# A change to a kernel

A Trainium2 kernel in raw Bass. Each change is traced through the code before it is run; then its result is given, and at the end why.

## The inputs

From the reference program:

~~~python
kernel_name = 'mk_gnn_resnorm_d1_gnn_r8_99b27d'
_drawn_inputs = setup_inputs
def setup_inputs(seed: int=0):
    np.random.seed(seed)
    _w = jnp.asarray
    def _rec_inputs():
        import jax
        import jax.numpy as jnp
        _gk = jax.random.key(seed)
        x = -0.0003713 + 1 * jax.random.normal(jax.random.fold_in(_gk, 1), (6250, 128), jnp.float32)
        _s = jax.random.randint(jax.random.fold_in(_gk, 2), (100000,), 0, 6250, jnp.int32)
        _d = jax.random.randint(jax.random.fold_in(_gk, 3), (100000,), 0, 6250, jnp.int32)
        _loop = jnp.arange(6250, dtype=jnp.int32)
        src = jnp.concatenate([_s, _d, _loop])
        dst = jnp.concatenate([_d, _s, _loop])
        _o = jnp.argsort(dst, stable=True)
        src = src[_o]
        dst = dst[_o]
        edge_attr_128 = 5.93493e-05 + 1.00006 * jax.random.normal(jax.random.fold_in(_gk, 11), (206250, 128), jnp.float32)
        return (x, src, dst, edge_attr_128)
    x, src, dst, edge_attr_128 = _rec_inputs()
    def _L0_gnn_setup():
        import jax, jax.numpy as jnp
        import numpy as np
        N_NODES = 12500
        N_EDGES = 75000
        HIDDEN = 128
        key = jax.random.key(seed)
        ks = jax.random.split(key, 12)
        s = 0.05
        x = jax.random.normal(ks[0], (N_NODES, HIDDEN), dtype=jnp.float32)
        edge_index = jax.random.randint(ks[1], (2, N_EDGES), 0, N_NODES, dtype=jnp.int64)
        edge_features = jax.random.normal(ks[2], (N_EDGES, HIDDEN), dtype=jnp.float32)
        global_feat = jax.random.normal(ks[3], (1, HIDDEN), dtype=jnp.float32)
        W_c = jax.random.normal(ks[4], (3 * HIDDEN, HIDDEN), dtype=jnp.float32) * s
        b_c = jnp.zeros((HIDDEN,), dtype=jnp.float32)
        W1 = jax.random.normal(ks[5], (HIDDEN, HIDDEN), dtype=jnp.float32) * s
        b1 = jnp.zeros((HIDDEN,), dtype=jnp.float32)
        W2 = jax.random.normal(ks[6], (HIDDEN, HIDDEN), dtype=jnp.float32) * s
        b2 = jnp.zeros((HIDDEN,), dtype=jnp.float32)
        W3 = jax.random.normal(ks[7], (HIDDEN, HIDDEN), dtype=jnp.float32) * s
        b3 = jnp.zeros((HIDDEN,), dtype=jnp.float32)
        return {'x': x, 'edge_index': edge_index, 'edge_features': edge_features, 'global_feat': global_feat, 'W_c': W_c, 'b_c': b_c, 'W1': W1, 'b1': b1, 'W2': W2, 'b2': b2, 'W3': W3, 'b3': b3}
    _L0_gnn_all = _L0_gnn_setup()
    _L0_gnn_in = {k: v for k, v in _L0_gnn_all.items() if k in ('global_feat', 'W_c', 'b_c', 'W1', 'b1', 'W2', 'b2', 'W3', 'b3')}
    del _L0_gnn_all
    return {'x': x, 'src': src, 'dst': dst, 'edge_attr_128': edge_attr_128, 'L0_gnn_global_feat': _L0_gnn_in['global_feat'], 'L0_gnn_W_c': _L0_gnn_in['W_c'], 'L0_gnn_b_c': _L0_gnn_in['b_c'], 'L0_gnn_W1': _L0_gnn_in['W1'], 'L0_gnn_b1': _L0_gnn_in['b1'], 'L0_gnn_W2': _L0_gnn_in['W2'], 'L0_gnn_b2': _L0_gnn_in['b2'], 'L0_gnn_W3': _L0_gnn_in['W3'], 'L0_gnn_b3': _L0_gnn_in['b3']}
def setup_inputs(seed=0):
    import zlib
    import numpy as np
    out = dict(_drawn_inputs(seed))
    spreads = {'L0_gnn_b_c': (0.0, 0.8),
     'L0_gnn_b1': (0.0, 0.8),
     'L0_gnn_b2': (0.0, 0.303),
     'L0_gnn_b3': (0.0, 0.1)}
    factors = {}
    for name, (base, spread) in spreads.items():
        noise = np.random.default_rng([zlib.crc32(name.encode()), seed]).standard_normal(out[name].shape)
        drawn = base * np.exp(spread * noise) if base else spread * noise
        out[name] = jnp.asarray(drawn.astype(out[name].dtype))
    for name, factor in factors.items():
        out[name] = (out[name] * factor).astype(out[name].dtype)
    return out
~~~

## The kernel

This version passes the check below. Parts that the changes do not touch are left out, as marked.

~~~python
import concourse.bass as bass
from concourse import mybir
from contextlib import ExitStack
def gnn_bucketed_edge_sum_mlp_layernorm(nc, x, xT, src, feats, glob, W_c, b_c, W1, b1, W2, b2, W3, b3, out):
    fp32, f16, i32 = mybir.dt.float32, mybir.dt.float16, mybir.dt.int32
    ALU = mybir.AluOpType
    ACT = mybir.ActivationFunctionType
    AX = mybir.AxisListType
    P = 128
    N, D = x.shape
    E = src.shape[0]
    TP = 128
    COLS = E // TP
    REST = E - COLS * TP
    TILES = COLS + 1
    ROWS = 3
    TPB = 2
    NBAT = TILES // TPB
    SLOTS = 120
    K = -(-N // P)
# ... lines 21 to 27 stand in the diff
    BLK = ROWS * ROWF
    CB = 4
    XS = 4
    BODY = CB * XS
    RS = 8
    AHEAD = RS + 3
    BODIES = (NBAT - 1) // BODY
    DIRECTS = BODIES - 1
    CHUNKS = -(-NBAT // CB)
    STREAMS = 2 * CB
# ... lines 38 to 48 stand in the diff
    TROWS = QR * P
    TSHIFT = 9
    assert TROWS == 1 << TSHIFT
    STEPS = -(-((E + K * (STREAMS * GAP + TROWS - 1)) // TROWS) // MS) * MS
    SURE = -(-(E + K * STREAMS * GAP) // TROWS)
    MOST = (E + K * (STREAMS * GAP + TROWS - 1)) // TROWS
# ... lines 55 to 61 left out
    assert PIECE << SIZES == TROWS and WRITES == K - 1 and BODIES - 2 == WRITES
    FAR = (SPT * SPARES + 1) * TROWS
    JUNK = (MOST + 2) * TROWS + FAR + STREAMS * SPARE
    DROWS = JUNK + K * (TROWS - PIECE)
    UNIT = 3
    RUNITS = ROWF // UNIT
    assert STEPS - MOST <= END_GAP // QR and SPT * QR * ROWF <= KS * P
    assert ROWF % UNIT == 0 and SLOTS * ROWS + ROWS <= SPARE and DROWS * RUNITS < 1 << 24 and STEPS <= 512
    NP_ = 125
    NT = N // NP_
    assert NP_ * NT == N
# ... lines 73 to 80 left out
    with ctx:
        def sb(name, shape, dt=fp32):
            return ctx.enter_context(nc.sbuf_tensor(name, shape, dt))
        def sem(name):
            return ctx.enter_context(nc.semaphore(name))
# ... lines 86 to 88 left out
        ones16 = sb("ones16", [P, P], f16)
        tri_at16 = sb("tri_at16", [P, ODD + P], f16)
        ident2_16 = sb("ident2_16", [P, 2, K], f16)
# ... lines 92 to 94 left out
        node_no = sb("node_no", [P, P], f16)
        tile_no = sb("tile_no", [P, STEPS], f16)
# ... lines 97 to 103 left out
        differ = sb("differ", [P, P])
        before16 = sb("before16", [P, P], f16)
        zero_col = sb("zero_col", [P, 1])
        arena_words = max(2 * TILES + TILES // 2 + XS * CB * TPB * ROWF + 4 * TPB * ROWS * SLOTS + STREAMS * BLK + 6 * JB + STEPS,
# ... lines 108 to 110 left out
        def carve(words, dt=fp32):
            a = arena[:, at[0]:at[0] + words]
            at[0] += words
            return a if dt == fp32 else a.bitcast(dt)
        ids_i = carve(TILES, i32)
        local1 = carve(TILES)
        key16 = carve(TILES // 2, f16)
        feat = carve(XS * CB * TPB * ROWF).rearrange("p (s t f) -> p s t f", s=XS, f=ROWF)
        plan_at = at[0]
# ... lines 120 to 128 stand in the diff
        at[0] = plan_end
        border = carve(JB)
        count_f = carve(JB)
        incl_f = carve(JB)
        by_list = carve(JB)
        tmp_f = carve(JB)
        whole16 = carve(JB // 2, f16)
        pair16 = carve(HALF // 2, f16)
        starts16 = carve(-(-STEPS // 2), f16)[:, 0:STEPS]
        assert at[0] <= arena_words + 64
        goto16 = sb("goto16", [P, JB], f16)
        first_i = sb("first_i", [P, BODIES], i32)
        first_hi = sb("first_hi", [P, BODIES], f16)
        first_lo = sb("first_lo", [P, BODIES], f16)
        ident128_16 = sb("ident128_16", [P, K], f16)
        direct_at = sb("direct_at", [P, TPB], i32)
        hotc = sb("hotc", [P, 2, CB, TPB, K], f16)
        of_bucket = sb("of_bucket", [P, 3, TILES], f16)
# ... lines 147 to 153 stand in the diff
        gap_at = sb("gap_at", [P, STREAMS], i32)
        diagonal = sb("diagonal", [P, 2, KS])
        tile_ends = sb("tile_ends", [P, 2, KS])
# ... lines 157 to 166 left out
        reach = sb("reach", [P, RS, P], f16)
        index = sb("index", [P, XS, CB], i32)
        sums = sb("sums", [P, KS * P])
# ... lines 170 to 212 left out
        ps = ctx.enter_context(nc.psum_tensor("ps", [P, 8, 512], fp32))
        CNT, BOFF, RISE, SMALL, PAIRS, WINDOW, PACKED = 0, 2, 0, 6, 7, 3, 4
        MOVED, RANK, GOTO = 0, 4, 6
        LIN1, LIN2, LIN3 = 2, 4, 6
        ids_loaded = sem("ids_loaded")
        pads_set = sem("pads_set")
        iota_set = sem("iota_set")
# ... lines 220 to 224 left out
        tables16_set = sem("tables16_set")
        keys_a = sem("keys_a")
        keys_made = sem("keys_made")
# ... lines 228 to 243 stand in the diff
        boff_done = sem("boff_done")
        border_made = sem("border_made")
        boff1_made = sem("boff1_made")
# ... lines 247 to 270 left out
        feats_loaded = [sem(f"feats_loaded{s}") for s in range(XS)]
# ... lines 272 to 287 left out
        scattered = [sem(f"scattered{o}") for o in range(STREAMS)]
# ... lines 289 to 298 left out
        ones_set = sem("ones_set")
# ... lines 300 to 335 left out
        def wait(eng, s, value):
            if not isinstance(value, int) or value > 0:
                eng.wait_ge(s, value)
# ... lines 339 to 342 left out
        def halves(a):
            return [a[:, h * HALF:(h + 1) * HALF] for h in range(2)]
# ... lines 345 to 348 left out
        def _(sp):
            sp.dma_start(ids_i[0:TP, 0:COLS], src_v).then_inc(ids_loaded, 16)
            sp.wait_ge(pads_set, 1)
            sp.dma_start(ids_i[0:REST, COLS:TILES], src[COLS * TP:E].rearrange("(p t) -> p t", t=1))\
              .then_inc(ids_loaded, 16)
# ... lines 354 to 365 left out
            def reload(i, s):
                if s == XS - 1:
                    sp.wait_ge(direct_landed, i * (16 * TPB))
                else:
                    sp.wait_ge(moved, packed(i, (s + 1 - XS) * CB))
# ... lines 371 to 391 left out
            for c in range(BODIES * XS, CHUNKS):
                sp.wait_ge(moved, packed(0, (c + 1 - XS) * CB))
# ... lines 394 to 399 left out
            for o in range(STREAMS):
                sp.wait_ge(scattered[o], (len(range(o, NBAT, STREAMS)) - (DIRECTS if o == STREAMS - 1 else 0)) * 16 + 16)
# ... lines 402 to 411 left out
            for c, (t0, nt) in enumerate(chunks):
# ... lines 413 to 418 left out
            for c, (t0, nt) in enumerate(chunks):
# ... lines 420 to 429 left out
        def _(pool):
            pool.iota(ids_i[:, COLS:TILES], [[0, 1]], base=K * P, channel_multiplier=0).then_inc(pads_set, 1)
            pool.iota(keys_k[:, :], [[1, K]], base=0, channel_multiplier=0,
# ... lines 433 to 438 stand in the diff
            pool.wait_ge(consts_set, 4)
            pool.affine_select(out=tri[:, :], in_=tri[:, :], compare_op=ALU.is_gt, fill=0.0, base=0,
                               pattern=[[1, P]], channel_multiplier=-1).then_inc(masks_set, 1)
            pool.affine_select(out=ident[:, :], in_=ident[:, :], compare_op=ALU.not_equal, fill=1.0, base=-1,
                               pattern=[[1, P + 1]], channel_multiplier=-1).then_inc(masks_set, 1)
            pool.affine_select(out=gap_rows[:, :], in_=gap_rows[:, :], compare_op=ALU.not_equal,
                               fill=float(SPARE), base=-K, pattern=[[0, 1]], channel_multiplier=1)\
                .then_inc(masks_set, 1)
            pool.affine_select(out=far_rows[:, :], in_=far_rows[:, :], compare_op=ALU.not_equal,
                               fill=FAR - 0.5 * ROWS, base=-K, pattern=[[0, 1]], channel_multiplier=1)\
                .then_inc(masks_set, 1)
            for t, pattern, base, mult in (
                    (block_no[:, :], [[1, P]], 0, 0), (slot_no[:, :, :], [[1, ROWS], [ROWS, SLOTS]], 1, 0),
                    (node_no[:, :], [[1, P]], 1, 0), (tile_no[:, :], [[1, STEPS]], 0, 0),
                    (part_row[:, :], [[0, 1]], 0, ROWS * RUNITS),
                    (spare_no[:, :], [[TROWS, WRITES]], 0, 0),
                    *((junk_no[:, j, :], [[TROWS - PIECE, K]], JUNK + PIECE * ((1 << j) - 1), 0) for j in range(SIZES)),
                    *((size_no[:, j, :], [[0, K]], 2 * PIECE << j, 0) for j in range(SIZES))):
                pool.iota(t, pattern, base=base, channel_multiplier=mult,
                          allow_small_or_imprecise_dtypes=True).then_inc(iota_set, 1)
# ... lines 459 to 470 stand in the diff
                pool.indirect_dma_start(
                    units, bass.IndirectOffsetOnAxis(ap=gap_at[0:K, o:o + 1], axis=0),
                    zero_src[0:K, 0:(GAP if o < STREAMS - 1 else END_GAP) * ROWF], None).then_inc(scattered[o], 16)
            pool.wait_ge(last_zeroed, 16)
            def scatter(i, k):
                s, b = k // CB % XS, k % CB
                o = k % STREAMS
                if b == 0:
                    pool.wait_ge(index_ready, i * XS + (k // CB + 1))
                pool.wait_ge(rows_ready, packed(i, k + 1))
                if isinstance(i, int) and k < STREAMS:
# ... lines 482 to 487 left out
            def scatter_direct(i):
                pool.wait_ge(direct_ready, i + 1)
                pool.wait_ge(scattered[STREAMS - 1], i * 16 + 32)
                if not isinstance(i, int):
                    pool.nop(nofuse=True)
                for t in range(TPB):
                    pool.indirect_dma_start(
                        units, bass.IndirectOffsetOnAxis(ap=direct_at[0:TP, t:t + 1], axis=0),
                        feat[0:TP, XS - 1, (CB - 1) * TPB + t, :], None).then_inc(direct_landed, 16)
# ... lines 497 to 506 left out
            def add_sums(s, m):
# ... lines 508 to 510 left out
                wait(pool, added, s)
# ... lines 512 to 543 left out
                    rstd(c)
                    normalise(c)
        @block.vector
        def _(dve):
# ... lines 548 to 576 stand in the diff
                dve.tensor_scalar(unpack_odd[0:K2, :, 0], eye[0:K2, 0:K2], -1.0, None, ALU.mult).then_inc(unpack_set, 1)
                dve.tensor_tensor(unpack_above[0:K2, :, 0], ident[0:K2, 0:K2], eye[0:K2, 0:K2], ALU.subtract)\
                   .then_inc(unpack_set, 1)
                dve.tensor_copy(tri_at16[:, ODD:ODD + KS], tri[:, 0:KS]).then_inc(tables16_set, 1)
                dve.tensor_copy(ident2_16[0:K, 0, :], eye[0:K, 0:K]).then_inc(tables16_set, 1)
                dve.tensor_copy(ident2_16[ODD:ODD + K, 1, :], eye[ODD:ODD + K, ODD:ODD + K]).then_inc(tables16_set, 1)
                dve.tensor_scalar(ident128_16[0:K, :], eye[0:K, 0:K], float(P), None, ALU.mult).then_inc(tables16_set, 1)
                for at_ in (0, ODD):
                    dve.tensor_copy(before16[:, at_:at_ + KS], tri[:, 0:KS]).then_inc(tables16_set, 1)
                    dve.memset(before16[:, at_ + KS:at_ + KS + 1], float(P)).then_inc(tables16_set, 1)
                    dve.tensor_tensor(differ[:, at_:at_ + KS + 1], eye[:, 0:KS + 1], ident[:, 0:KS + 1], ALU.subtract)\
                       .then_inc(tables16_set, 1)
# ... lines 589 to 602 stand in the diff
                dve.tensor_tensor(hotc[0:TP, s % 2, :, :, :].rearrange("p b t k -> p (b t) k")[:, 0:n, :],
                                  keys_k[0:TP, :].unsqueeze(1).to_broadcast([TP, n, K]),
                                  key16[0:TP, bass.ds(c * (CB * TPB), n)].unsqueeze(2).to_broadcast([TP, n, K]),
                                  ALU.is_equal).then_inc(hot_made, 1)
            def slots(i, s):
                c = i * XS + s
                n = TPB * (CB if not isinstance(i, int) else chunk_batches(c))
                dve.wait_ge(ranked, c + 1)
                wait(dve, slot_made, c)
# ... lines 612 to 614 left out
                   .then_inc(picked_made, 1)
                dve.wait_ge(picked_made, c + 1)
                wait(dve, perm_made, packed(i, (s - 1) * CB) * TPB)
# ... lines 618 to 633 stand in the diff
            dve.wait_ge(pairs_counted, K2)
            both = (HALF, NBAT - HALF)
            for h, part in enumerate(halves(above16)):
                dve.tensor_scalar(part[0:K2, 0:both[h]], ps[0:K2, CNT + h, 0:both[h]], 1.0 / STEP2, 1024.0 - 0.2421875,
                                  ALU.mult, ALU.add).then_inc(above_made, 1)
            dve.wait_ge(above_made, 2)
            dve.tensor_scalar(above16[0:K2, 0:NBAT], above16[0:K2, 0:NBAT], -1024.0, None, ALU.add).then_inc(above_made, 1)
            dve.wait_ge(above_made, 3)
# ... lines 642 to 660 stand in the diff
            dve.wait_ge(scanned, 1)
            dve.tensor_scalar(small_i[0:KS, 0:1], incl_f[0:KS, JB - 1:JB], float(TROWS - 1), None, ALU.add)\
               .then_inc(tiles_a, 1)
            dve.wait_ge(tiles_a, 1)
            dve.tensor_single_scalar(small_i[0:KS, 0:1], small_i[0:KS, 0:1], TSHIFT, ALU.logical_shift_right)\
               .then_inc(tiles_a, 1)
            dve.wait_ge(tiles_a, 2)
            dve.tensor_copy(small16[0:KS, 0:1], small_i[0:KS, 0:1]).then_inc(tiles_made, 1)
            dve.wait_ge(base_done, 1)
            dve.tensor_copy(small[0:KS, 0:1], ps[0:KS, SMALL, 0:1]).then_inc(base_a, 1)
            dve.tensor_scalar(small[0:KS, 1:2], ps[0:KS, SMALL, 0:1], float(TROWS), far_rows[0:KS, :], ALU.mult, ALU.add)\
               .then_inc(base_made, 1)
            dve.tensor_scalar(small[0:KS, 2:3], ps[0:KS, SMALL, 0:1], float(TROWS), float(-GAP), ALU.mult, ALU.add)\
               .then_inc(base_made, 1)
            dve.wait_ge(base_made, 2)
            dve.tensor_scalar(gap_at[0:K, :], incl_ends[0:K, :], small[0:K, 2:3], float(RUNITS),
                              ALU.add, ALU.mult).then_inc(gap_at_made, 1)
            dve.wait_ge(base_made, 2)
            by_turn = [a[0:KS, :].rearrange("p (s c) -> p c s", s=STREAMS) for a in (incl_f, by_list)]
            dve.scalar_tensor_tensor(tmp_f[0:KS, :].rearrange("p (c s) -> p c s", s=STREAMS), by_turn[0], small[0:KS, 1:2], by_turn[1],
                                     ALU.add, ALU.subtract).then_inc(places_a, 1)
            dve.wait_ge(iota_set, 7)
# ... lines 683 to 686 left out
            dve.tensor_copy(small[0:KS, 5:6], small_i[0:KS, 0:1]).then_inc(base_a, 1)
            dve.wait_ge(base_a, 2)
            dve.tensor_tensor(small[0:KS, 3:4], small[0:KS, 0:1], small[0:KS, 5:6], ALU.add).then_inc(base_a, 1)
            dve.tensor_tensor(small[0:KS, 4:5], small[0:KS, 2:3], incl_f[0:KS, JB - 1:JB], ALU.add).then_inc(base_a, 1)
# ... lines 691 to 694 left out
            dve.tensor_scalar(diagonal[0:KS, 1, :], eye, small[0:KS, 4:5], None, ALU.mult).then_inc(diagonal_made, 1)
# ... lines 696 to 703 left out
            def firsts():
# ... lines 705 to 709 left out
                dve.tensor_scalar(first_i[0:K, :], first_i[0:K, :], float(-P), -1.0, ALU.mult, ALU.add).then_inc(firsts_a, 1)
                dve.wait_ge(firsts_a, 2)
                dve.tensor_tensor(first_lo[0:K, :], first_i[0:K, :], at_, ALU.add).then_inc(firsts_made, 1)
            def zero_writes():
                dve.wait_ge(iota_set, 17)
# ... lines 715 to 717 left out
                dve.scalar_tensor_tensor(lack_i[0:1, 0, :], tile_end, float(-GAP), rows_end, ALU.add, ALU.subtract)                   .then_inc(lack_made, 1)
# ... lines 719 to 730 left out
                dve.tensor_tensor(piece_row[0:1, :, :], piece_row[0:1, :, :],
                                  last_start[0:1, :].unsqueeze(1).to_broadcast([1, SIZES, K]), ALU.add).then_inc(pieces_made, 1)
# ... lines 733 to 738 left out
            def permutation(i, k):
# ... lines 740 to 742 left out
                if is_direct(k):
                    turn = i + k // BODY
                    wait(dve, direct_landed, turn * (16 * TPB))
# ... lines 746 to 748 left out
                wait(dve, moved, packed(i, k - 3))
# ... lines 750 to 757 left out
            dve.tensor_scalar(starts16[0:KS, :], tile_no[0:KS, :], small[0:KS, 0:1], None, ALU.is_ge)\
               .then_inc(starts_made, 1)
            def place(i, k):
                last = isinstance(i, int)
                s, b = k // CB, k % CB
                c = i * XS + s
# ... lines 764 to 767 left out
                if not last or k + 2 < NBAT:
                    permutation(i, k + 2)
            def place_body(i):
                for k in range(BODY):
# ... lines 772 to 777 stand in the diff
                       .then_inc(window_made, 1)
            zero_writes()
            with dve.Fori(1, BODIES - 1) as i:
                place_body(i)
            for g in range((BODIES - 1) * BODY, NBAT):
                place(0, g)
            def mark_nodes(s, m, turn):
                dve.wait_ge(members_loaded[m], turn * 16 + 16)
                wait(dve, summed, s - 3)
# ... lines 787 to 819 left out
            def statistics(c):
# ... lines 821 to 825 left out
                wait(dve, shift_ready, c - 1)
# ... lines 827 to 864 left out
        def _(act):
# ... lines 866 to 868 left out
                act.dma_start(w_sb[:, :], w).then_inc(weights_loaded, 16)
            for c_sb, v in ((col_glob, glob.rearrange("a k -> (a k)")), (col_bc, b_c), (col_b1, b1), (col_b2, b2)):
                act.dma_start(c_sb[:, :], v.rearrange("(k a) -> k a", a=1)).then_inc(weights_loaded, 16)
# ... lines 872 to 888 stand in the diff
            act.wait_ge(boff_done, 3)
            act.activation(pair16[:, :], ps[:, PAIRS, 0:HALF], ACT.Identity, scale=float(ROWS), bias=1.0)\
               .then_inc(boff1_made, 1)
            def reached(g, r):
                wait(act, reach_used, g + 1 - RS)
                if not isinstance(g, int):
                    act.nop(nofuse=True)
                act.activation(reach[:, r, :], block_no[:, :], ACT.Sign, bias=border[:, bass.ds(g, 1)])\
                   .then_inc(reach_made, 1)
            def indices(c, s, turn, body):
                n = CB if not isinstance(c, int) else chunk_batches(c)
                act.wait_ge(reach_used, c * CB + n)
                if not isinstance(c, int) or c >= XS:
                    for b in range(CB - s % 2):
                        act.wait_ge(scattered[s % 2 * CB + b], turn * 16)
                    if s == 1:
                        act.wait_ge(scattered[STREAMS - 1], 16 + body * 16)
                act.activation(index[0:SLOTS, s, 0:n], ps[0:SLOTS, GOTO + s % 2, 0:n], ACT.Identity,
                               scale=4.0 * RUNITS, bias=part_row[0:SLOTS, :]).then_inc(index_ready, 1)
            act.wait_ge(border_made, 2)
            act.wait_ge(iota_set, 7)
# ... lines 910 to 914 left out
            def set_locals(i, s):
                c = i * XS + s
                act.wait_ge(feats_loaded[s % XS], (i + s // XS) * 16 + 16)
# ... lines 918 to 924 left out
            def take_rows(i, k):
                o, turn = k % STREAMS, i * (BODY // STREAMS) + k // STREAMS
                act.wait_ge(moved, packed(i, k + 1))
                if o == STREAMS - 1:
                    body = i + k // BODY
                    wait(act, direct_landed, body * (16 * TPB))
                    wait(act, scattered[o], body * 16 + (32 if k % BODY == BODY - 1 else 16))
                elif not isinstance(i, int) or turn:
                    act.wait_ge(scattered[o], turn * 16 + 16)
                act.activation(rows[0:SLOTS, o, :], ps[0:SLOTS, MOVED + k % CB, 0:BLK], ACT.Copy).then_inc(rows_ready, 1)
            act.wait_ge(local_a, 2)
            for c in range(XS - 2):
# ... lines 937 to 940 left out
            def take(i, k):
                ends = isinstance(i, int)
                s, b = k // CB, k % CB
                c = i * XS + s
                if b == CB - 1 and (not ends or c + XS - 2 < CHUNKS):
                    set_locals(i, s + (XS - 2))
                if b == 1 and (not ends or c + 1 < CHUNKS):
                    indices(c + 1, (s + 1) % XS, i * (XS // 2) + (s + 1) // 2, i + (s + 1) // XS)
                if not is_direct(k):
                    take_rows(i, k)
                if not ends or k + AHEAD < NBAT:
# ... lines 952 to 957 stand in the diff
            for g in range((BODIES - 1) * BODY, NBAT):
                take(0, g)
            act.wait_ge(turned_w, 1)
            act.activation(wcT[:, :, :], ps[:, 4, 0:2 * D], ACT.Copy).then_inc(turned_w_copied, 1)
            act.wait_ge(const_c_done, 1)
            act.activation(const_c[:, :], ps[:, 6, 0:1], ACT.Identity, bias=col_bc[:, :]).then_inc(const_c_ready, 1)
            act.wait_ge(folded, 1)
            act.activation(wxa[:, :, :], ps[:, 5, 2 * D:4 * D], ACT.Copy).then_inc(folded_ready, 1)
            act.wait_ge(const_1_done, 1)
            act.activation(const_1[:, :], ps[:, 6, 1:2], ACT.Identity, bias=col_b1[:, :]).then_inc(const_1_ready, 1)
            act.wait_ge(const_2_done, 1)
            act.activation(const_2[:, :], ps[:, 6, 2:3], ACT.Identity, bias=col_b2[:, :]).then_inc(const_2_ready, 1)
            act.wait_ge(b3_spread, 1)
            act.activation(b3all[:, :], ps[:, 7, 0:D], ACT.Copy).then_inc(b3_ready, 1)
            act.wait_ge(const_1_ready, 1)
            act.wait_ge(const_2_ready, 1)
            act.activation(less_1[:, :], const_1[:, :], ACT.Copy, scale=-1.0).then_inc(less_ready, 1)
            act.activation(less_2[:, :], const_2[:, :], ACT.Copy, scale=-1.0).then_inc(less_ready, 1)
            def log1p_exp(layer, c):
# ... lines 977 to 979 left out
                wait(act, hidden[layer], c - 1)
                z = ps[:, (LIN1, LIN2)[layer] + c % 2, 0:n]
                bias = (const_1, const_2)[layer]
                act.activation(a, z, ACT.Abs, bias=bias[:, :]).then_inc(abs_done[layer], 1)
                act.wait_ge(abs_done[layer], c + 1)
                act.activation(a, a, ACT.Exp, scale=-1.0).then_inc(exp_done[layer], 1)
                act.wait_ge(exp_done[layer], c + 1)
                act.activation(a, a, ACT.Ln, bias=1.0).then_inc(log_done[layer], 1)
            def guess_rstd(c):
# ... lines 989 to 992 left out
                wait(act, shift_ready, c - 1)
                act.activation(guess[0:NP_, c % 2, 0:nt], logv[0:NP_, c % 2, 0:nt], ACT.Exp, scale=-0.5)\
                   .then_inc(guess_ready, 1)
            def evict_sums(s, m):
                act.wait_ge(summed, s + 1)
                wait(act, added, s - 3)
                act.activation(staged[:, m % 4, :], ps[:, m, 0:P], ACT.Copy).then_inc(evicted, 1)
            def last_apart(s, m, turn):
                act.wait_ge(members_loaded[m], turn * 16 + 16)
                wait(act, last_marked, s - 1)
                act.activation(apart[:, m % 2, :], node_no[:, :], ACT.Abs, scale=-1.0,
                               bias=members[:, m, QR * ROWF - 1:QR * ROWF]).then_inc(apart_made, 1)
            def last_mark(s, m):
                act.wait_ge(apart_made, s + 1)
                wait(act, summed, s - 3)
# ... lines 1008 to 1032 left out
                    log1p_exp(1, step - 2)
                if 0 <= step - 5 < NCH:
                    guess_rstd(step - 5)
        @block.tensor
# ... lines 1037 to 1042 stand in the diff
                    for t in range(TPB):
# ... lines 1044 to 1065 stand in the diff
                  .then_inc(boff_done, 1)
            for odd in range(2):
                at_ = (1 - odd) * ODD
                mm = pe.matmul(ps[:, PAIRS, 0:HALF], tri_at16[0:K, at_:at_ + P],
                               whole16[0:K, :].rearrange("p (j a) -> p j a", a=2)[:, :, odd], start=(odd == 0), stop=(odd == 1))
            mm.then_inc(boff_done, 1)
            pe.wait_ge(tiles_made, 1)
            pe.matmul(ps[0:KS, SMALL, 0:1], tri16[0:KS, 0:KS], small16[0:KS, 0:1], start=True, stop=True)\
              .then_inc(base_done, 1)
            def rank(i, s):
                c, s, i = i * XS + s, s % XS, i + s // XS
# ... lines 1077 to 1079 left out
                wait(pe, slot_made, c - 1)
# ... lines 1081 to 1084 left out
                for t in range(1, TPB):
                    for before in range(t):
                        pe.matmul(out_[:, :, t, :], ones16[0:TP, 0:TP], hot_[:, :, before, :], start=False, stop=False)
                if s == XS - 1 and not (isinstance(i, int) and i >= DIRECTS):
# ... lines 1089 to 1108 left out
            def move(i, k):
                c, s, b = i * XS + k // CB, k // CB % XS, k % CB
                if b == 0:
                    pe.wait_ge(feats_loaded[s], (i + k // CB // XS) * 16 + 16)
# ... lines 1113 to 1115 left out
                wait(pe, rows_ready, packed(i, k - 3))
# ... lines 1117 to 1123 left out
            def gotos(i, s):
                c, nb = i * XS + s, CB if not isinstance(i, int) else chunk_batches(i * XS + s)
                wait(pe, index_ready, c - 1)
# ... lines 1127 to 1177 left out
            def sum_members(s, m):
                pe.wait_ge(marked, s + 1)
                pe.wait_ge(last_marked, s + 1)
                wait(pe, evicted, s + 1 - MS)
# ... lines 1182 to 1190 left out
            def linear1(c):
                t0, nt = chunks[c]
                out1 = ps[:, LIN1 + c % 2, 0:nt * NP_]
                wait(pe, hidden[0], c - 1)
# ... lines 1195 to 1202 left out
            def linear2(c):
                n = chunks[c][1] * NP_
                pe.wait_ge(hidden[0], c + 1)
                wait(pe, hidden[1], c - 1)
                pe.matmul(ps[:, LIN2 + c % 2, 0:n], w2[:, :], act_h[:, 0, c % 2, 0:n], start=True, stop=True)\
                  .then_inc(lin_done[1], 1)
            def linear3(c):
                pe.wait_ge(hidden[1], c + 1)
                wait(pe, resid_done, c - 1)
# ... lines 1212 to 1242 left out
~~~

## The check

Each version is built for the chip and then run in the instruction-level simulator with its race detector on. The run must end, and the outputs must be finite and agree with the reference within bounds. A version can fail by a data race, a semaphore race, a deadlock, NaN or inf, wrong values, a read of memory that it has not written, or a refusal by the build. The simulator fills memory that was never written with NaN and refuses most reads of bytes that still belong to an earlier tile. The race detector takes semaphore waits and drains, with what follows from them, as order. Queue order serves between TensorE's matmuls and transposes, except in the row-tile case below; on another engine it does not order a compute instruction's write after an earlier compute instruction's read, whatever the distance. It also counts as data races, when nothing orders them, two engines on one PSUM bank and 32-partition quadrant, reads included; two matmuls from different row tiles of one tiling mode into one bank and quadrant; and two Pool instructions in which different Q7 cores both read or both write the same 16 partitions, the cores being counted from each operand's start partition. A wait on an engine's compute instruction covers its earlier compute instructions. Most reads of SBUF or PSUM bytes last written under another tensor's name are refused, padding included.

## Change 1, to the kernel above

~~~diff
--- before.py
+++ after.py
@@ -21,7 +21,9 @@
     KS = K + 1
     K2 = (K + 1) // 2
     STEP2 = 512
-    GRP = 2048 // STEP2
+    GRP = 4
+    RAMP = STEP2 - 1
+    LOWS = [2 * RAMP * (r - 2) for r in range(GRP)]
     FARS = -(-K2 // GRP)
     FBUF = 3
     ROWF = D + 1
@@ -38,11 +40,12 @@
     JB = -(-NBAT // STREAMS) * STREAMS
     TURNS = JB // STREAMS
     HALF = JB // 2
+    SPLIT = HALF // STREAMS * STREAMS
     GAP = ROWS
     ODD = 64
     assert NBAT * TPB == TILES and NBAT - HALF <= HALF <= 512
     assert (TP * TPB + K * (ROWS - 1)) // ROWS <= SLOTS <= P and ROWS * ROWF <= 512
-    assert TP * TPB * 2 <= STEP2 and 1024 + TP * TPB * GRP <= 2048 and K % 2 == 1 and K % (2 * GRP) == 1
+    assert TP * TPB * 2 <= STEP2 and K % 2 == 1 and -2048 <= LOWS[0] and LOWS[-1] + STEP2 <= 2048 and JB - SPLIT <= 512
     assert ROWS == 3
     MS = 8
     QR = 4
@@ -120,9 +123,7 @@
         perm = carve(4 * TPB * ROWS * SLOTS).rearrange("p (s t n) -> p s t n", s=4, t=TPB)
         rows = carve(STREAMS * BLK).rearrange("p (s n) -> p s n", s=STREAMS)
         plan_end, at[0] = at[0], plan_at
-        stair = carve(TILES)
-        stairs16 = [carve(TILES // 2, f16) for _ in range(FBUF)]
-        half16 = carve(TILES // 2, f16)
+        ramps16 = [carve(TILES // 2, f16) for _ in range(FBUF)]
         above16 = carve(JB // 2, f16)
         odd16 = carve(JB // 2, f16)
         assert at[0] <= plan_end
@@ -147,7 +148,9 @@
         to_pair = sb("to_pair", [P, 2 * K2 - 1], f16)
         unpack_odd = sb("unpack_odd", [P, K2, 2], f16)
         unpack_above = sb("unpack_above", [P, K2, 2], f16)
-        unpack_all = sb("unpack_all", [1, K2, 2], f16)
+        unpack_all = sb("unpack_all", [1, K], f16)
+        lift = sb("lift", [1, FARS, GRP], f16)
+        batch_edges = sb("batch_edges", [1, 1], f16)
         small = sb("small", [P, 12])
         small_i = sb("small_i", [P, 2], i32)
         small16 = sb("small16", [P, 1], f16)
@@ -228,16 +231,16 @@
         local_a = sem("local_a")
         local_made = sem("local_made")
         unpack_set = sem("unpack_set")
-        halves_made = sem("halves_made")
-        stair_made = sem("stair_made")
-        stairs_made = sem("stairs_made")
+        lift_set = sem("lift_set")
+        ramp_made = sem("ramp_made")
+        ramps_made = sem("ramps_made")
+        list_zeroed = sem("list_zeroed")
+        pads_zeroed = sem("pads_zeroed")
         pairs_made = sem("pairs_made")
         pairs_counted = sem("pairs_counted")
         above_made = sem("above_made")
         odd_made = sem("odd_made")
         unpacked = sem("unpacked")
-        counts_a = sem("counts_a")
-        counts_b = sem("counts_b")
         listed = sem("listed")
         thirds_a = sem("thirds_a")
         whole_made = sem("whole_made")
@@ -433,6 +436,10 @@
                       allow_small_or_imprecise_dtypes=True).then_inc(iota_set, 1)
             pool.memset(zero_col[:, :], 0.0).then_inc(zero_made, 1)
             pool.memset(tri[:, :], 1.0).then_inc(consts_set, 1)
+            pool.memset(before16[:, :], 0.0).then_inc(ones_set, 1)
+            pool.memset(differ[:, :], 0.0).then_inc(ones_set, 1)
+            pool.memset(tri_at16[:, :], 0.0).then_inc(ones_set, 1)
+            pool.memset(ident2_16[:, :, :], 0.0).then_inc(ones_set, 1)
             pool.memset(ident[:, :], 0.0).then_inc(consts_set, 1)
             pool.memset(gap_rows[:, :], float(GAP)).then_inc(consts_set, 1)
             pool.memset(far_rows[:, :], -0.5 * ROWS).then_inc(consts_set, 1)
@@ -459,12 +466,8 @@
             pool.memset(ones16[:, :], 1.0).then_inc(ones_set, 1)
             pool.memset(ones[:, :], 1.0).then_inc(ones_set, 1)
             pool.memset(ones32[:, :], 1.0).then_inc(ones_set, 1)
-            pool.memset(before16[:, :], 0.0).then_inc(ones_set, 1)
-            pool.memset(count_f[:, :], 0.0).then_inc(ones_set, 1)
+            pool.memset(by_list[:, :], 0.0).then_inc(list_zeroed, 1)
             pool.memset(tmp_f[:, :], 1.0).then_inc(ones_set, 1)
-            pool.memset(differ[:, :], 0.0).then_inc(ones_set, 1)
-            pool.memset(tri_at16[:, :], 0.0).then_inc(ones_set, 1)
-            pool.memset(ident2_16[:, :, :], 0.0).then_inc(ones_set, 1)
             pool.wait_ge(zeros_set, 1)
             pool.wait_ge(gap_at_made, 1)
             for o in range(STREAMS):
@@ -548,29 +551,19 @@
             dve.memset(to_pair[:, :], 0.0).then_inc(bucket_set, 1)
             dve.memset(unpack_odd[:, :, :], 0.0).then_inc(unpack_set, 1)
             dve.memset(unpack_above[:, :, :], 0.0).then_inc(unpack_set, 1)
-            dve.memset(unpack_all[:, :, :], 0.0).then_inc(unpack_set, 1)
+            dve.memset(unpack_all[:, :], 0.0).then_inc(unpack_set, 1)
+            dve.memset(batch_edges[:, :], float(TP * TPB)).then_inc(lift_set, 1)
+            for r in range(GRP):
+                dve.memset(lift[:, :, r], float(-LOWS[r])).then_inc(lift_set, 1)
+            for packed16 in (above16, odd16):
+                dve.memset(packed16[0:K2, NBAT:JB], 0.0).then_inc(pads_zeroed, 1)
             dve.wait_ge(bucket_set, 1)
             dve.memset(to_pair[:, K2 - 1:K2], 1.0).then_inc(bucket_set, 1)
             dve.wait_ge(unpack_set, 3)
-            dve.memset(unpack_all[:, :, 0], float(TP * TPB)).then_inc(unpack_set, 1)
-            dve.wait_ge(unpack_set, 4)
-            dve.memset(unpack_all[:, 1:K2, :].rearrange("p (a b) t -> p a b t", b=GRP)[:, :, GRP - 1, 0],
-                       float(-TP * TPB * (GRP - 1))).then_inc(unpack_set, 1)
-            dve.wait_ge(ids_loaded, 32)
-            dve.tensor_scalar(key16[0:TP, :], ids_i[0:TP, :], 1.0 / P, 1025.0 - 0.5 + 0.5 / P, ALU.mult, ALU.add)\
-               .then_inc(keys_a, 1)
-            dve.wait_ge(keys_a, 1)
-            dve.tensor_scalar(key16[0:TP, :], key16[0:TP, :], -1025.0, None, ALU.add).then_inc(keys_made, 1)
-            dve.wait_ge(keys_made, 1)
-            dve.tensor_scalar(half16[0:TP, :], key16[0:TP, :], 0.5, 1024.0 - 0.2421875, ALU.mult, ALU.add).then_inc(halves_made, 1)
-            dve.wait_ge(halves_made, 1)
-            dve.tensor_scalar(half16[0:TP, :], half16[0:TP, :], -1024.0, None, ALU.add).then_inc(halves_made, 1)
-            dve.wait_ge(halves_made, 2)
-            dve.scalar_tensor_tensor(stair[0:TP, :], half16[0:TP, :], float(STEP2 - 2), key16[0:TP, :], ALU.mult, ALU.add)\
-               .then_inc(stair_made, 1)
+            dve.memset(unpack_all[:, 0:1], 1.0).then_inc(unpack_set, 1)
             def masks():
                 dve.wait_ge(masks_set, 4)
-                dve.wait_ge(ones_set, 9)
+                dve.wait_ge(ones_set, 4)
                 eye = ident[:, 1:P + 1]
                 dve.tensor_copy(tri16[:, :], tri[:, :]).then_inc(tables16_set, 1)
                 dve.tensor_copy(unpack_odd[0:K2, :, 1], eye[0:K2, 0:K2]).then_inc(unpack_set, 1)
@@ -589,14 +582,18 @@
             def mark_pair(j):
                 wait(dve, pairs_counted, j - 2)
                 if j < GRP:
-                    dve.wait_ge(stair_made, 1)
-                    source = stair
+                    dve.wait_ge(ramp_made, 1)
                 else:
-                    dve.wait_ge(stairs_made, j // GRP)
-                    source = stairs16[j // GRP % FBUF]
-                low = float(j % GRP * STEP2)
-                dve.tensor_scalar(of_bucket[0:TP, j % 3, :], source[0:TP, :], low + STEP2, low, ALU.min, ALU.max)\
-                   .then_inc(pairs_made, 1)
+                    dve.wait_ge(ramps_made, j // GRP)
+                low = float(LOWS[j % GRP])
+                dve.tensor_scalar(of_bucket[0:TP, j % 3, :], ramps16[j // GRP % FBUF][0:TP, :], low + STEP2, low,
+                                  ALU.min, ALU.max).then_inc(pairs_made, 1)
+            SOON = 2 * XS * CB * TPB
+            def set_local(a, b):
+                dve.wait_ge(keys_made, 1)
+                dve.tensor_scalar(local1[0:TP, a:b], key16[0:TP, a:b], float(-P), 1.0, ALU.mult, ALU.add).then_inc(local_a, 1)
+                dve.wait_ge(local_a, 1 if a == 0 else 3)
+                dve.tensor_tensor(local1[0:TP, a:b], local1[0:TP, a:b], ids_i[0:TP, a:b], ALU.add).then_inc(local_a, 1)
             def hot(c, s):
                 n = TPB * (CB if not isinstance(c, int) else chunk_batches(c))
                 wait(dve, slot_made, c - 1)
@@ -618,16 +615,20 @@
                 if s % XS == 1:
                     wait(dve, direct_ready, i if not isinstance(i, int) else min((c - 1) // XS, DIRECTS))
                 dve.tensor_reduce(slot_f[0:TP, s % 2, 0:n], picked[0:TP, 0:n, :], AX.X, ALU.add).then_inc(slot_made, 1)
-            for j in range(K2):
+            masks()
+            dve.wait_ge(ids_loaded, 32)
+            dve.tensor_scalar(key16[0:TP, :], ids_i[0:TP, :], 1.0 / P, 1025.0 - 0.5 + 0.5 / P, ALU.mult, ALU.add)\
+               .then_inc(keys_a, 1)
+            dve.wait_ge(keys_a, 1)
+            dve.tensor_scalar(ramps16[0][0:TP, :], key16[0:TP, :], float(RAMP), float(LOWS[0] - (RAMP - 1) - 1025 * RAMP),
+                              ALU.mult, ALU.add).then_inc(ramp_made, 1)
+            mark_pair(0)
+            dve.tensor_scalar(key16[0:TP, :], key16[0:TP, :], -1025.0, None, ALU.add).then_inc(keys_made, 1)
+            for j in range(1, K2):
                 mark_pair(j)
-                if j == K2 // 3:
-                    masks()
                 if j == K2 // 2:
-                    dve.tensor_scalar(local1[0:TP, :], key16[0:TP, :], float(-P), 1.0, ALU.mult, ALU.add).then_inc(local_a, 1)
-                if j == K2 // 2 + 4:
-                    dve.wait_ge(local_a, 1)
-                    dve.tensor_tensor(local1[0:TP, :], local1[0:TP, :], ids_i[0:TP, :], ALU.add).then_inc(local_a, 1)
-                if j == K2 // 2 + 8:
+                    set_local(0, SOON)
+                if j == K2 // 2 + 6:
                     dve.wait_ge(iota_set, 1)
                     hot(0, 0)
             hot(1, 1)
@@ -642,19 +643,16 @@
             for h, (low, high) in enumerate(zip(halves(odd16), halves(above16))):
                 dve.scalar_tensor_tensor(low[0:K2, 0:both[h]], high[0:K2, 0:both[h]], float(-STEP2),
                                          ps[0:K2, CNT + h, 0:both[h]], ALU.mult, ALU.add).then_inc(odd_made, 1)
-            dve.wait_ge(unpacked, 1)
-            dve.wait_ge(iota_set, 1)
-            dve.wait_ge(ones_set, 9)
-            dve.tensor_copy(count_f[0:K, 0:HALF], ps[0:K, PACKED, 0:HALF]).then_inc(counts_a, 1)
-            dve.wait_ge(counts_a, 1)
-            dve.wait_ge(counts_b, 1)
-            dve.tensor_scalar(whole16[0:K, :], count_f[0:K, :], 1.0 / ROWS, 1024.0 + 1.0 / ROWS, ALU.mult, ALU.add)\
-               .then_inc(thirds_a, 1)
-            dve.wait_ge(thirds_a, 1)
+            dve.wait_ge(pads_zeroed, 2)
+            for h, (a, b) in enumerate(((0, SPLIT), (SPLIT, JB))):
+                dve.wait_ge(unpacked, h + 1)
+                dve.tensor_scalar(whole16[0:K, a:b], ps[0:K, PACKED + h, 0:b - a], 1.0 / ROWS, 1024.0 + 1.0 / ROWS,
+                                  ALU.mult, ALU.add).then_inc(thirds_a, 1)
+            dve.wait_ge(thirds_a, 2)
             dve.tensor_scalar(whole16[0:K, :], whole16[0:K, :], -1024.0, None, ALU.add).then_inc(whole_made, 1)
             dve.wait_ge(masks_set, 4)
             list_ends, incl_ends = (a[0:KS, :].rearrange("p (s c) -> p s c", s=STREAMS)[:, :, TURNS - 1] for a in (by_list, incl_f))
-            dve.wait_ge(listed, 1)
+            dve.wait_ge(listed, 2)
             dve.tensor_scalar(list_ends, list_ends, gap_rows[0:KS, :], None, ALU.add).then_inc(gaps_added, 1)
             dve.wait_ge(gaps_added, 1)
             dve.tensor_tensor_scan(incl_f[0:KS, :], tmp_f[0:KS, :], by_list[0:KS, :], 0.0, ALU.mult, ALU.add).then_inc(scanned, 1)
@@ -772,6 +770,8 @@
                     place(i, k)
             for g in range(BODY):
                 place(0, g)
+                if g == BODY // 2:
+                    set_local(SOON, TILES)
                 if g == 1:
                     dve.wait_ge(window_done, 1)
                     dve.tensor_scalar(window[:, :], ps[0:1, WINDOW, 0:STEPS], -1.0, float(P), ALU.add, ALU.mult)\
@@ -872,17 +872,17 @@
             act.dma_start(b3row[:, :], b3.rearrange("(a k) -> a k", a=1)).then_inc(weights_loaded, 16)
             act.wait_ge(zero_made, 1)
             act.activation(sums[:, :], zero_col[:, :].to_broadcast([P, KS * P]), ACT.Copy).then_inc(zeros_set, 1)
-            act.wait_ge(stair_made, 1)
+            act.wait_ge(keys_made, 1)
             for m in range(1, FARS):
-                wait(act, pairs_made, (m - FBUF + 1) * GRP if m > FBUF else 0)
-                act.activation(stairs16[m % FBUF][0:TP, :], stair[0:TP, :], ACT.Copy, bias=float(-2048 * m)).then_inc(stairs_made, 1)
-            act.wait_ge(unpacked, 2)
-            act.wait_ge(ones_set, 9)
-            act.activation(count_f[0:K, HALF:NBAT], ps[0:K, PACKED + 1, 0:NBAT - HALF], ACT.Copy).then_inc(counts_b, 1)
-            act.wait_ge(counts_b, 1)
-            act.wait_ge(counts_a, 1)
-            act.activation(by_list[0:KS, :].rearrange("p (s c) -> p c s", s=STREAMS),
-                           count_f[0:KS, :].rearrange("p (c s) -> p c s", s=STREAMS), ACT.Copy).then_inc(listed, 1)
+                wait(act, pairs_made, (m - FBUF + 1) * GRP if m >= FBUF else 0)
+                act.activation(ramps16[m % FBUF][0:TP, :], key16[0:TP, :], ACT.Copy, scale=float(RAMP),
+                               bias=float(LOWS[0] - (RAMP - 1) - 2 * RAMP * GRP * m)).then_inc(ramps_made, 1)
+            act.wait_ge(list_zeroed, 1)
+            for h, (a, b) in enumerate(((0, SPLIT // STREAMS), (SPLIT // STREAMS, TURNS))):
+                act.wait_ge(unpacked, h + 1)
+                act.activation(by_list[0:K, :].rearrange("p (s c) -> p c s", s=STREAMS)[:, a:b, :],
+                               ps[0:K, PACKED + h, 0:(b - a) * STREAMS].rearrange("p (c s) -> p c s", s=STREAMS), ACT.Copy)\
+                   .then_inc(listed, 1)
             for h, part in enumerate(halves(border)):
                 act.wait_ge(boff_done, h + 1)
                 act.activation(part[:, :], ps[:, BOFF + h, 0:HALF], ACT.Copy, scale=-1.0, bias=0.5).then_inc(border_made, 1)
@@ -952,6 +952,7 @@
                     reached(i * BODY + (k + AHEAD), (k + AHEAD) % RS)
             for k in range(BODY):
                 take(0, k)
+            act.wait_ge(local_a, 4)
             with act.Fori(1, BODIES - 1) as i:
                 for k in range(BODY):
                     take(i, k)
@@ -1037,6 +1038,10 @@
         def _(pe):
             pe.wait_ge(bucket_set, 2)
             both = (HALF, NBAT - HALF)
+            pe.wait_ge(lift_set, 1 + GRP)
+            for h, n in enumerate(both):
+                pe.matmul(ps[0:K2, CNT + h, 0:n], lift[:, :, :].rearrange("p a b -> p (a b)")[:, 0:K2],
+                          batch_edges[:, :].to_broadcast([1, n]), start=True, stop=False)
             for j in range(K2):
                 pe.wait_ge(pairs_made, j + 1)
                 for h, n in enumerate(both):
@@ -1044,22 +1049,23 @@
                         mm = pe.matmul(ps[0:K2, CNT + h, 0:n], to_pair[0:TP, K2 - 1 - j:2 * K2 - 1 - j],
                                        of_bucket[0:TP, j % 3, h * HALF * TPB:(h * HALF + n) * TPB]
                                        .rearrange("p (j t) -> p j t", t=TPB)[:, :, t],
-                                       start=(j == 0 and t == 0), stop=(j == K2 - 1 and t == TPB - 1))
+                                       start=False, stop=(j == K2 - 1 and t == TPB - 1))
                 mm.then_inc(pairs_counted, 1)
-            pe.wait_ge(ones_set, 9)
-            pe.wait_ge(unpack_set, 8)
-            unpack = [a.rearrange("p j t -> p (j t)")[:, 0:K] for a in (unpack_all, unpack_above, unpack_odd)]
-            for h, n in enumerate(both):
-                pe.matmul(ps[0:K, PACKED + h, 0:n], unpack[0], ones16[0:1, 0:1].to_broadcast([1, n]), start=True, stop=False)
+            pe.wait_ge(unpack_set, 7)
+            unpack_lists = [a.rearrange("p j t -> p (j t)")[0:K2, 0:K] for a in (unpack_above, unpack_odd)]
             pe.wait_ge(above_made, 3)
-            for h, n in enumerate(both):
-                pe.matmul(ps[0:K, PACKED + h, 0:n], unpack[1][0:K2, :], halves(above16)[h][0:K2, 0:n], start=False, stop=False)
-            for h, n in enumerate(both):
-                pe.wait_ge(odd_made, h + 1)
-                pe.matmul(ps[0:K, PACKED + h, 0:n], unpack[2][0:K2, :], halves(odd16)[h][0:K2, 0:n], start=False, stop=True)\
+            pe.wait_ge(pads_zeroed, 2)
+            for h, (a, b) in enumerate(((0, SPLIT), (SPLIT, JB))):
+                pe.matmul(ps[0:K, PACKED + h, 0:b - a], unpack_lists[0], above16[0:K2, a:b], start=True, stop=False)
+                n = min(b, NBAT) - a
+                pe.matmul(ps[0:K, PACKED + h, 0:n], unpack_all[:, :], batch_edges[:, :].to_broadcast([1, n]), start=False, stop=False)
+            pe.wait_ge(odd_made, 2)
+            for h, (a, b) in enumerate(((0, SPLIT), (SPLIT, JB))):
+                pe.matmul(ps[0:K, PACKED + h, 0:b - a], unpack_lists[1], odd16[0:K2, a:b], start=False, stop=True)\
                   .then_inc(unpacked, 1)
+            pe.wait_ge(ones_set, 8)
             pe.wait_ge(tables16_set, 11)
-            pe.wait_ge(ones_set, 9)
+            pe.wait_ge(ones_set, 8)
             pe.wait_ge(whole_made, 1)
             for h, part in enumerate(halves(whole16)):
                 pe.matmul(ps[:, BOFF + h, 0:HALF], before16[0:K, :], part[0:K, :], start=True, stop=True)\
~~~

### Trace

1. The diff in order.
   - Constants: `GRP = 4`, `RAMP = 511`, `LOWS`, `SPLIT`, and a new assert.
   - Arena: `stair`, `stairs16`, `half16` become three `ramps16`; `above16` and `odd16` move down.
   - New tensors: `lift`, `batch_edges`; `unpack_all` becomes `[1, K]`.
   - Semaphores: `lift_set`, `ramp_made`, `ramps_made`, `list_zeroed`, `pads_zeroed` added; `halves_made`, `stair_made`, `stairs_made`, `counts_a`, `counts_b` gone.
   - Pool: four memsets move ahead, the `count_f` memset goes, `by_list` is zeroed; `ones_set` totals 8.
   - DVE: lift and pad memsets, `mark_pair` from ramps, `set_local` in two parts, `whole16` straight from PSUM.
   - ACT: ramps from `key16`, `by_list` straight from PSUM, a wait for `local_a` 4.
   - PE: lift matmuls open CNT and CNT+1; unpacking into PACKED and PACKED+1 is split at `SPLIT`.

2. Sizes. N = 6250 gives K = 49, K2 = 25, FARS = 7. E = 206250 gives COLS = 1611, TILES = 1612, NBAT = 806, JB = 808, TURNS = 101, HALF = 404, SPLIT = 400, JB-SPLIT = 408. LOWS = -2044, -1022, 0, 1022. The assert needs -2048 <= -2044 and 1534 <= 2048, and 49 % 2 = 1. All hold.

3. Are the ramp values right? `key16` first holds 1025+b, so `ramps16[0]` = 511(b+1025) - 2554 - 523775 = 511b - 2554. For pair j < 4, low = 1022(j-2). Bucket 2j gives low-510, clamped to low; 2j+1 gives low+1; 2j+2 gives low+512. Every kept value has magnitude at most 2048, exact in fp16. ACT uses b after `keys_made` with bias -2554-4088m, which matches j = 4m+r for m = 1, 3 and 6. The values agree.

4. Does the lift cancel the lows? A batch sums 256 slots, giving 256·low + odd + 512·above. `lift` column j is -LOWS[j%4] and `batch_edges` is 256, so odd + 512·above stays. `start=True` is now only on the lift matmul in each bank. It covers the 404 or 402 columns later accumulated, in the same quadrant. `lift_set` reaches 1+4 = 5, the waited value. It closes.

5. Unpacking: list 2j is above(j-1) - above(j) - odd(j), and list 0 adds 256 through `unpack_all[:, 0:1]` = 1. The second piece starts with 408 columns from zeroed pads and adds 256 over min(808, 806)-400 = 406 columns, so columns 806 and 807 remain 0. `unpack_set` counts 3+1+3 = 7, as awaited. This is sound.

6. Ramp buffers: m = 3 writes buffer 0 after `pairs_made` 4, when j = 0..3 have read it. m = 6 waits for 16, covering j = 12..15. m = 1 and 2 use fresh buffers. DVE waits `ramps_made` j//4 before reading. The in-place `key16` subtraction follows `mark_pair(0)`, whose `wait_ge(ramp_made, 1)` covers the earlier read of `key16`. No hazard and no cycle.

7. Arena reuse: the new plan buffers take 3·806 + 2·404 = 3226 words, under 2880+3096 = 5976. Later `perm` and `rows` writes come after the plan is consumed, through `pairs_counted`, `unpacked` and the chain behind them. All lie in one arena tensor. `count_f` loses the writers that the diff shows; whether an omitted line reads it is not visible.

8. `ones_set`: the first four increments are the moved memsets, which `masks()` awaits with 4. `ones16`, `ones`, `ones32` and `tmp_f` bring it to 8, which PE awaits. Pool needs nothing from DVE before them in the printed lines. Closed.

9. `set_local`: SOON = 64 columns. `local_a` goes 1, 2, then 3, 4; the internal waits are 1 and 3. ACT's body 0 reaches chunk 3+2 = 5, columns 40..47, below 64. ACT waits 4 before the dynamic loop, and DVE supplies it at g = 8 of its own body 0. It closes.

10. Who now reads PACKED and PACKED+1? DVE: `dve.wait_ge(unpacked, h + 1)` then `dve.tensor_scalar(whole16[0:K, a:b], ps[0:K, PACKED + h, 0:b - a], ...)`. ACT: `act.wait_ge(unpacked, h + 1)` then `act.activation(by_list..., ps[0:K, PACKED + h, ...], ACT.Copy)`. Before the change DVE read PACKED and ACT read PACKED+1.

11. Is there an order between those two reads? For h = 0 both engines wait for `unpacked` 1 and read partitions 0..48 of bank 4, quadrants 0 and 1. DVE's other wait is `pads_zeroed` 2, its own memsets. ACT's other wait is `list_zeroed` 1, from Pool. ACT waits for neither `thirds_a` nor `whole_made`; DVE waits for `listed` 2 only after both of its PSUM reads. For h = 1 both wait for `unpacked` 2 and read bank 5, again unordered. DVE's wait for `thirds_a` 2 is on its own reads.

12. Does read against read matter? The Trainium skill's PSUM page says ScalarE and VectorE reading one bank and quadrant together raise `PSUM_COLLISION`, even on disjoint columns. The check counts reads too. Both sides become ready on the same increment, so overlap is also likely in time.

13. Operand legality: DVE takes one PSUM input and writes SBUF; the strided ACT views have equal shapes (50 by 8 for h = 0, 51 by 8 for h = 1). The f16 broadcast of one element is a moving operand. No refusal is visible. `by_list` row 49 was zeroed by Pool before use, so no unwritten read appears.

14. Weighing: arithmetic, counts and buffer turns hold. The unordered DVE and ACT reads of banks 4 and 5 exist on every schedule and precede any later effect. The forecast is a data race by PSUM bank conflict, with the small doubt that some omitted line orders the two engines.

Verdict before the run: it fails with a data race (chance of passing: 4 in 100).

### Result

The version failed with a data race.

~~~text
PsumBankConflict: PSUM bank conflict (core 0): Activation READ(ps) and the earlier DVE READ(ps) both use PSUM bank 4, partitions 0-31, and nothing orders them: the earlier instruction is DVE instruction #65 and engine Activation is only synchronized with DVE instructions through #64.
Prior Instruction I-2855 : DVE TensorScalarPtr wait:S[unpacked]>=1 out=[dt.float16@arena_set+36348:[[39004, 49], [1, 400]]] in=[dt.float32@ps_set+2048:[[4096, 49], [1, 400]], 0.3333333333333333, 1024.3333333333333] op0=AluOpType.mult reverse0=False op1=AluOpType.add reverse1=False apply_transpose=False is_tensor_scalar_addr=False is_scalar_tensor_tensor=False is_tensor_tensor_scan=False negate_second_output=False  update:S[thirds_a]++1
Current Instruction I-3833 : ACT Activation wait:S[unpacked]>=1 out=[dt.float32@arena_set+16558:[[19502, 49], [1, 50], [101, 8]]] in=[dt.float32@ps_set+2048:[[4096, 49], [1, 400]], 0, 1, 0] func=ActivationFunctionType.Copy  update:S[listed]++1
~~~

## Trying a fix

Steps 10 to 12 found it: DVE #65 and the Activation, both after `unpacked` 1, read bank 4; ACT knows DVE only through #64. Bank 5 repeats it. ACT must wait for `thirds_a`. The scan likewise lost its order after Pool's `tmp_f` memset, needing `ones_set` 8.

~~~diff
--- before.py
+++ after.py
@@ -654,4 +654,5 @@
             list_ends, incl_ends = (a[0:KS, :].rearrange("p (s c) -> p s c", s=STREAMS)[:, :, TURNS - 1] for a in (by_list, incl_f))
             dve.wait_ge(listed, 2)
+            dve.wait_ge(ones_set, 8)
             dve.tensor_scalar(list_ends, list_ends, gap_rows[0:KS, :], None, ALU.add).then_inc(gaps_added, 1)
             dve.wait_ge(gaps_added, 1)
@@ -881,4 +882,5 @@
             for h, (a, b) in enumerate(((0, SPLIT // STREAMS), (SPLIT // STREAMS, TURNS))):
                 act.wait_ge(unpacked, h + 1)
+                act.wait_ge(thirds_a, h + 1)
                 act.activation(by_list[0:K, :].rearrange("p (s c) -> p c s", s=STREAMS)[:, a:b, :],
                                ps[0:K, PACKED + h, 0:(b - a) * STREAMS].rearrange("p (c s) -> p c s", s=STREAMS), ACT.Copy)\
~~~

Each `thirds_a` increment follows the DVE read of its bank, so both pairs of reads are ordered. DVE needs `listed` only after both increments, so no cycle forms. `ones_set` reaches 8 with the `tmp_f` memset, without waiting for DVE in the printed lines. `tiles_made` still puts later TensorE work behind the ACT reads. A left-out reader of `count_f` or `local1` is the remaining risk; passing is likely. Chance of passing: 85 in 100.

The patched version passed the check.

The run confirms that the two waits together pass; the patched version was not run on a chip. The patch cures the fault, and neither hunk was tested alone. It gives up simultaneous first reads of a bank, yet DVE may read bank 5 while ACT reads bank 4. "ACT must wait for `thirds_a`" is too strong: DVE waiting for `listed` could order a bank's reads too. The forecast's `count_f` and `local1` risk rested on left-out lines.

## Why change 1 failed

The deciding rule is in the check and the skill's PSUM page: two engines on one bank and quadrant collide, reads included.

Before change 1, PACKED belonged to DVE and PACKED+1 to ACT; the rest came from `count_f` in SBUF behind `counts_a` and `counts_b`. On a chip, overlapping reads raise `PSUM_COLLISION` and mostly return wrong data, by the skill page.

The trace in hindsight. The forecast was right; steps 10 to 12 decided it. Step 8 is false in "Closed": besides PE and `masks()`, DVE's `tensor_tensor_scan` reads `tmp_f`, whose Pool memset makes `ones_set` 8. DVE had waited only for 4, and ACT's `list_zeroed` covers Pool only through the `by_list` memset that precedes it. PE's wait for 8 comes after both `unpacked` increments. The old waits for 9 protected this read; the patched version adds `dve.wait_ge(ones_set, 8)`. The trace missed that second race, and no run reported it. Step 7 rested on left-out lines for `count_f`. The first result settles step 14's doubt that a hidden line orders the reads of bank 4.

To carry over. When a change drops an SBUF staging copy and lets DVE and ACT read the same PSUM bank and 32-partition quadrant directly, check that waits order the two reads. Also, when a semaphore threshold is lowered or removed, list every later reader of each buffer it covered.
